# A change to a kernel

A Trainium2 kernel in raw Bass. Each change is traced through the code before it is run; then its result is given, and at the end why.

## The inputs

From the reference program:

~~~python
kernel_name = 'mk_metaformer_d2_conv_nchw96_09e4d5'
~~~

The reference program's inputs, by name, type and shape:

~~~text
x: float32 [2, 96, 256, 256]
L0_conv_qkv_w: float32 [288, 96]
L0_conv_qkv_b: float32 [288]
L0_conv_proj_w: float32 [96, 96]
L0_conv_proj_b: float32 [96]
L0_conv_rel_height: float32 [23, 16]
L0_conv_rel_width: float32 [23, 16]
L0_ffn_W1: float32 [384, 96]
L0_ffn_b1: float32 [384]
L0_ffn_W2: float32 [96, 384]
L0_ffn_b2: float32 [96]
L1_conv_f_w: float32 [96, 96]
L1_conv_f_b: float32 [96]
L1_conv_v_w: float32 [96, 96]
L1_conv_v_b: float32 [96]
L1_conv_proj_w: float32 [96, 96]
L1_conv_proj_b: float32 [96]
L1_conv_sim_alpha: float32 [1]
L1_conv_sim_beta: float32 [1]
L1_ffn_W1: float32 [384, 96]
L1_ffn_b1: float32 [384]
L1_ffn_W2: float32 [96, 384]
L1_ffn_b2: float32 [96]
~~~

## The kernel

This version passes the check below. Parts that the changes do not touch are left out, as marked.

~~~python
from collections import namedtuple
from contextlib import ExitStack
import numpy as np
import concourse.bass as bass
from concourse import mybir
ALU = mybir.AluOpType
ACT = mybir.ActivationFunctionType
AX = mybir.AxisListType
F32 = mybir.dt.float32
I32 = mybir.dt.int32
F16 = mybir.dt.float16
F8 = mybir.dt.float8e5
BATCH, C, SIDE = 2, 96, 256
FOLD = 2
QUADS = BATCH * FOLD * FOLD
QS_ = SIDE // FOLD
WS, HALO = 8, 2
KW = WS + 2 * HALO
NH, DH = 6, 16
NG = NH // 2
PADW = QS_ + 2 * HALO
STRIPS = QS_ // WS
NW = QS_ // WS
# ... lines 24 to 28 left out
COLUMN = FOLD * STRIPS
# ... lines 30 to 33 left out
TILES = NW // 2
HID = 4 * C
NK = HID // 128
E1, M1 = 4, 4
DC = C // E1
EM = E1 * M1
# ... lines 40 to 43 left out
MAGIC = float(0x5F3759DF)
N = QUADS * STRIPS
LAG_B = STRIPS + 2
# ... lines 47 to 52 stand in the diff
    def at(self, step, k):
        return step * self.count + (k + 1 - self.lag * self.count)
On = namedtuple("On", "ahead b1 b2 b c1 c2 c3 next_b next_c1 x2 reused")
def stage(n):
    return On(ahead=n + 1 < N, b1=n >= 1, b2=n >= 2, b=LAG_B <= n < LAG_B + N,
              c1=LAG_C <= n < LAG_C + N, c2=LAG_C < n <= LAG_C + N, c3=LAG_C + 1 < n <= LAG_C + N + 1,
              next_b=LAG_B <= n + 1 < LAG_B + N, next_c1=LAG_C <= n + 1 < LAG_C + N,
              x2=n + 2 < N, reused=n > LAG_B)
def build(nc, x, tok, consts, out, x2_kept, xn2_kept, sims_kept, top_xn, top_keys):
    with ExitStack() as ctx:
# ... lines 63 to 66 left out
        def semaphore(name):
# ... lines 68 to 76 left out
        queries = sb("queries", [128, NG, NW, 64])
# ... lines 78 to 105 left out
        h8 = sb("h8", [128, NK, 2, 512], F8)
# ... lines 107 to 111 left out
        w2q = [sb(f"w2q{i}", [128, NK, C], F8) for i in range(2)]
        b1e = sb("b1e", [128, NK], F8)
        b1q = [sb(f"b1q{i}", [128, NK]) for i in range(2)]
# ... lines 115 to 125 left out
        dots, cosines, sims, winners, ranks = (
            sb(name, [128, TILES * E1, M1]) for name in ("dots", "cosines", "sims", "winners", "ranks"))
# ... lines 128 to 134 left out
        h8c = sb("h8c", [128, NK, 2, 512], F8)
# ... lines 136 to 138 left out
        pool_parts = sb("pool_parts", [PROW, STRIPS, 2])
# ... lines 140 to 146 left out
        headmask = sb("headmask", [C, E1, M1])
        order = sb("order", [128, TILES * E1, M1])
# ... lines 149 to 152 left out
        centre = sb("centre", [C, M1])
        centre_sq = sb("centre_sq", [C, M1])
        centre_n = sb("centre_n", [C, M1])
        centre_b = sb("centre_b", [C, E1, M1])
        pooled_all = sb("pooled_all", [PROW, E1, M1])
        gathered = sb("gathered", [PROW, E1, M1])
# ... lines 159 to 162 left out
        agg = sb("agg", [C, E1, M1])
        mix_w = sb("mix_w", [128, 4, C])
        best = sb("best", [128, TILES * E1])
        simw = sb("simw", [128, TILES, SW])
        squares = [kst[0:C, TOP + c * CH:TOP + (c + 1) * CH] for c in range(3)]
# ... lines 168 to 173 stand in the diff
        feat_sq = later[:, a1 + TILES * 128:a1 + TILES * 128 + TILES * C].rearrange(
            "p (t c) -> p t c", c=C)
        probs_flat = probs[:, :, :, :].rearrange("p b i n -> p (b i n)")
        w1f = probs_flat[0:C, 0:HID]
        w2f = probs_flat[:, HID:HID + NK * C].rearrange("p (k c) -> p k c", k=NK)
        b2f = probs_flat[:, 2 * HID:2 * HID + C]
        b1f = probs_flat[:, 3 * HID:3 * HID + NK]
# ... lines 181 to 186 left out
        bank = [ctx.enter_context(nc.psum_tensor(f"bank{i}", [128, 512], F32)) for i in range(2)]
        work = bank
        scores_x = ctx.enter_context(nc.psum_tensor("scores_x", [128, 2, 512], F32))
        score = [scores_x[:, e, :] for e in range(2)]
# ... lines 191 to 219 left out
        s_ready = signal("s_ready", TILES)
        max_ready = signal("max_ready", TILES)
        s_shifted = signal("s_shifted", TILES)
# ... lines 223 to 252 left out
        y_evac = signal("y_evac", 2)
# ... lines 254 to 271 left out
        xc_loaded = semaphore("xc_loaded")
# ... lines 273 to 276 left out
        mixed = signal("mixed", 2, LAG_C)
# ... lines 278 to 282 left out
        zct_ready = signal("zct_ready", 2, LAG_C + 1)
        hc_ready = signal("hc_ready", 2 * NK, LAG_C + 1)
        hc_evac = signal("hc_evac", 2 * NK, LAG_C + 1)
# ... lines 286 to 291 left out
        out_stored = semaphore("out_stored")
# ... lines 293 to 300 left out
        gate = semaphore("gate")
# ... lines 302 to 308 left out
        def _(sp):
# ... lines 310 to 369 left out
            def load_keys(n):
# ... lines 371 to 374 left out
                sp.wait_ge(s_ready.sem, s_ready.at(n, 0))
# ... lines 376 to 381 left out
            def load_residual(n):
                sp.wait_ge(x1_ready.sem, x1_ready.at(n, 0))
                sp.sem_inc(gate, 1)
                sp.wait_ge(s_ready.sem, s_ready.at(n, 2))
# ... lines 386 to 393 left out
            def store_x2(n):
                sp.wait_ge(x2_ready.sem, x2_ready.at(n, 2))
                sp.sem_inc(gate, 1)
                sp.dma_start(x2_kept[n, :, :], x2[:, :, :].rearrange("p t c -> p (t c)")
                             ).then_inc(x2_stored, 16)
            def store_sims(n):
                sp.wait_ge(simw_ready.sem, simw_ready.at(n, 1))
                sp.sem_inc(gate, 1)
                sp.dma_start(sims_kept[n - LAG_B, :, :], simw[:, :, :].rearrange("p t e -> p (t e)")
                             ).then_inc(simw_stored, 16)
            def load_b(n, par, reused):
                if reused:
                    sp.wait_ge(gather_ready.sem, gather_ready.at(n - 2, 1))
                    sp.sem_inc(gate, 1)
                sp.wait_ge(xn2_stored, (n - LAG_B) * 16 + 16)
                sp.sem_inc(gate, 1)
                sp.dma_start(xn2b[par].rearrange("p t c -> p (t c)"), xn2_kept[n - LAG_B, :, :]
                             ).then_inc(b_loaded, 16)
# ... lines 412 to 418 left out
            def load_xc(n, par, reused):
                sp.wait_ge(x2_stored, (n - LAG_C) * 16 + 16)
                sp.sem_inc(gate, 1)
                if reused:
                    sp.wait_ge(out_stored, (n - LAG_C) * 16 - 16)
# ... lines 424 to 429 stand in the diff
                sp.dma_start(out[n - LAG_C - 2, :, :], xc[par].rearrange("p t c -> p (t c)")
                             ).then_inc(out_stored, 16)
            def strip(n, par, on, column=0):
# ... lines 433 to 437 left out
                if on.c3:
                    store_out(n, par)
                if on.x2:
                    load_x(n + 2)
                if on.c1:
                    load_xc(n, par, on.c3)
                if on.next_c1:
                    load_sims(n + 1)
                if on.next_b:
                    load_b(n + 1, 1 - par, on.reused)
                if on.b1:
                    store_x2(n - 1)
                if on.ahead:
# ... lines 451 to 465 stand in the diff
            load_x(-2)
            load_x(-1)
# ... lines 468 to 475 left out
            with sp.Fori(0, STRIPS - 1) as s:
                strip(s + 2, 0, stage(2))
            strip(LAG_B - 1, 1, stage(LAG_B - 1))
            for n in range(LAG_B, LAG_B + 2):
                strip(n, n % 2, stage(n))
            with sp.Fori(0, STRIPS // 2 - 3) as s:
                for par in range(2):
                    strip(2 * s + (LAG_B + 2 + par), par, stage(LAG_B + 2))
# ... lines 484 to 487 left out
            for j in range(2, STARTS + 1):
                first = max((j - 1) * COLUMN, LAG_C + 2)
                with sp.Fori(0, (j * COLUMN - 2 - first) // 2) as s:
# ... lines 491 to 495 left out
            for n in range(N - 2, N):
                strip(n, n % 2, stage(n))
# ... lines 498 to 513 stand in the diff
            sp.wait_ge(simw_stored, N * 16 + 16)
        @block.tensor
        def _(pe):
            mm = nc.tensor.matmul
            def setup():
                for sig in (mean_ready, var_ready, rstd_spread, k_ready, v_ready, q_ready, s_ready,
# ... lines 520 to 524 left out
                for i in range(n_wq):
                    if i >= 2:
                        pe.wait_ge(wq_stored, i - 1)
                    mm(work[i % 2][0:PROW, :], wqx[:, :], wq_m[:, i * 512:(i + 1) * 512],
# ... lines 529 to 531 left out
            def mean(n, c):
# ... lines 533 to 536 left out
                mm(work[c % 2][0:PROW, 0:CH], mean_w[:, :], x_flat[0:C, c * CH:(c + 1) * CH],
                   start=True, stop=True).then_inc(mean_ready.sem, 1)
            def variance(n, c, on=None):
                if c == 0 and on and on.b:
                    pe.wait_ge(ft_ready.sem, ft_ready.at(n - 1, 2))
                elif c == 0 and on and on.b1:
# ... lines 543 to 549 left out
            def spread(n, c):
# ... lines 551 to 558 left out
                for j in range(4):
                    t = 4 * c + j
                    last = nc.tensor.transpose(work[spread_bank[c]][0:C, j * VT:(j + 1) * VT],
                                               rs_x[0:VT, t:t + 1].to_broadcast([VT, C]), ident[0:VT, 0:VT])
                last.then_inc(rstd_spread.sem, 1)
            def make_keys(n, c):
                if c == 0:
                    pe.wait_ge(normed.sem, normed.at(n, 3))
                if c < 2:
                    if not isinstance(n, int) or n > 0:
                        pe.wait_ge(s_shifted.sem, s_shifted.at(n, 0))
                else:
                    pe.wait_ge(k_stored.sem, k_stored.at(n, c - 1))
                mm(score[c % 2][0:C, 0:CH], wk[0:PROW, :], xn_new[0:PROW, c * CH:(c + 1) * CH],
                   start=True, stop=True).then_inc(k_ready.sem, 1)
            def make_queries(n, i, on=None):
                p, g = i // NG, i % NG
                if i == 0:
                    pe.wait_ge(normed.sem, normed.at(n, 3))
                    pe.wait_ge(halo_ready.sem, halo_ready.at(n, 1))
                if i >= 2:
                    pe.wait_ge(q_stored.sem, q_stored.at(n, i - 1))
                if g == 0:
                    pe.wait_ge(xt_ready.sem, xt_ready.at(n, p + 1))
                dst = work[i % 2][:, :].rearrange("p (w y x) -> p w y x", y=WS, x=WS)
                rows = xn[0:PROW, HALO:HALO + WS, HALO:HALO + QS_].rearrange(
                    "p y (w r x) -> p r y w x", r=2, x=WS)[:, p]
                for j in range(WS):
                    for e in range(2):
                        mm(dst[64 * e:64 * e + 32, :, :, j], wq[0:PROW, p * WS + j, 2 * g + e, :],
                           xt[0:PROW, p, j, :, :], start=True, stop=True,
                           skip_group_check=True, tile_position=(0, 64 * e))
                        last = mm(dst[64 * e + 32:64 * e + 64, :, j, :], wq[0:PROW, 2 * WS + j, 2 * g + e, :],
                                  rows[:, j], start=True, stop=True,
                                  skip_group_check=True, tile_position=(0, 64 * e + 32))
                last.then_inc(q_ready.sem, 1)
# ... lines 595 to 609 left out
            def attend(n, k, on):
                ahead, b1, b2 = on.ahead, on.b1, on.b2
                def scores(p):
# ... lines 613 to 616 left out
                    else:
                        pe.wait_ge(s_shifted.sem, s_shifted.at(n, p))
# ... lines 619 to 628 left out
                    last.then_inc(s_ready.sem, 1)
                def flip(p, e):
                    pe.wait_ge(s_shifted.sem, s_shifted.at(n, p + 1))
# ... lines 632 to 639 left out
                    if b1 and p == 5:
                        pe.wait_ge(y_evac.sem, y_evac.at(n - 1, 1 + e))
                    if on.c2 and p in (6, 7):
                        pe.wait_ge(hc_evac.sem, hc_evac.at(n, 2 * p - 11 + e))
# ... lines 644 to 705 left out
                for p in range(TILES):
                    if p + 1 < TILES:
                        scores(p + 1)
                    if p == 0:
                        if on.c3:
                            pe.wait_ge(hc_evac.sem, hc_evac.at(n - 1, 6))
                        if on.c2:
                            pe.wait_ge(mixed.sem, mixed.at(n - 1, 2))
# ... lines 714 to 727 left out
                    if p == 4:
# ... lines 729 to 731 left out
                        if on.c2:
                            pe.wait_ge(zct_ready.sem, zct_ready.at(n, 2))
# ... lines 734 to 737 left out
                    if p == 5:
                        pe.wait_ge(v_stored.sem, v_stored.at(n, 6))
                        make_values(n, 3, work)
# ... lines 741 to 753 left out
                    if p == 0:
                        if ahead:
                            mean(n + 1, 1)
                        if on.c3:
                            pe.wait_ge(exp_ready.sem, exp_ready.at(n, 2))
                            output_c(n, 0)
                            output_c(n, 1)
# ... lines 761 to 772 left out
                    if p == 3 and on.c2:
# ... lines 774 to 777 left out
                    if p == 4 and on.c1:
# ... lines 779 to 798 left out
                    if on.c2 and p in (5, 6, 7):
                        pe.wait_ge(exp_ready.sem, exp_ready.at(n, 2 * p + 2))
                        hidden_c(n, 2 * p - 10)
# ... lines 802 to 809 stand in the diff
                        pe.wait_ge(hc_evac.sem, hc_evac.at(n, 5))
                    mix(n, 0, fill)
                if ahead:
                    make_queries(n + 1, 2)
                flip_heads(1)
                if ahead:
                    make_queries(n + 1, 3)
                if on.c1:
                    if on.c2:
                        pe.wait_ge(hc_evac.sem, hc_evac.at(n, 6))
                    mix(n, 1, fill)
                project(1)
                if ahead:
                    make_queries(n + 1, 4)
                    make_queries(n + 1, 5)
# ... lines 825 to 839 left out
            def hidden(f, i):
                u, k = i // NK, i % NK
# ... lines 842 to 852 left out
            def output(f, u):
                pe.wait_ge(h_quant.sem, h_quant.at(f, NK * (u + 1)))
                pe.wait_ge(y_evac.sem, y_evac.at(f, 0))
                pe.wait_ge(h_evac.sem, h_evac.at(f, 2 * NK))
                pe.sem_inc(gate, 1)
                for j in range(4):
                    for k in range(NK):
                        last = mm(fill[u][:, j * C:(j + 1) * C],
                                  h8[:, k, u, j * 128:(j + 1) * 128], w2q[0][:, k, :],
                                  start=(k == 0), stop=(k == NK - 1))
# ... lines 863 to 869 left out
            def flip_features(n, u, par):
                if u == 0:
                    pe.wait_ge(b_loaded, (n - LAG_B) * 16 + 16)
# ... lines 873 to 878 left out
            def features(n, u):
                pe.wait_ge(ft_ready.sem, ft_ready.at(n, u + 1))
                for j in range(4):
                    last = mm(work[u][:, j * (C + EM):(j + 1) * (C + EM)], xn2_t[:, 4 * u + j, :],
# ... lines 883 to 903 left out
            def mix(n, u, dst):
                pe.wait_ge(st_ready.sem, st_ready.at(n, 1))
                mm(dst[u][:, 0:4 * C], simw_t[:, u, :], mix_w[:, :, :].rearrange("p t c -> p (t c)"),
                   start=True, stop=True).then_inc(mix_ready.sem, 1)
            def flip_zc(n, u):
                pe.wait_ge(zc_ready.sem, zc_ready.at(n, u + 1))
                pe.sem_inc(gate, 1)
                for j in range(4):
                    last = mm(work[u][0:C, j * 128:(j + 1) * 128], z8c[:, 4 * u + j, :], ident8[:, :],
                              start=True, stop=True)
                last.then_inc(zct_flip.sem, 1)
            def hidden_c(n, i):
                u, k = i // NK, i % NK
                if k == 0:
                    pe.wait_ge(zct_ready.sem, zct_ready.at(n, u + 1))
                pe.wait_ge(hc_evac.sem, hc_evac.at(n, max(i - 1, 0)))
                pe.sem_inc(gate, 1)
                mm(hidden_bank[i % 2], w1q[1][:, k * 128:(k + 1) * 128], z8ct[:, u, :],
                   start=True, stop=True).then_inc(hc_ready.sem, 1)
            def output_c(n, u):
                pe.wait_ge(hc_quant.sem, hc_quant.at(n - 1, NK * (u + 1)))
                pe.sem_inc(gate, 1)
                for j in range(4):
                    for k in range(NK):
                        last = mm(fill[u][:, j * C:(j + 1) * C],
                                  h8c[:, k, u, j * 128:(j + 1) * 128], w2q[1][:, k, :],
                                  start=(k == 0), stop=(k == NK - 1))
                last.then_inc(yc_ready.sem, 1)
            def strip(n, k, on):
                attend(n, k, on)
                if not on.ahead:
                    pe.wait_ge(hc_evac.sem, hc_evac.at(n, 6))
                    pe.wait_ge(mixed.sem, mixed.at(n, 2))
# ... lines 937 to 939 left out
                    for i in range(2 * NK):
                        hidden(n, i)
                    output(n, 0)
                    output(n, 1)
                    pe.wait_ge(gather_added.sem, gather_added.at(n, 1))
# ... lines 945 to 955 stand in the diff
                    flip_features(n, 0, k % 2)
# ... lines 957 to 967 stand in the diff
                    flip_zc(n, 0)
                    flip_zc(n, 1)
                    if on.c3:
# ... lines 971 to 981 stand in the diff
                flat = gathered[:, :, :].rearrange("p e m -> p (e m)")
                if centres:
# ... lines 984 to 987 left out
                else:
                    pe.wait_ge(st_ready.sem, st_ready.at(n, 0))
                    pe.wait_ge(mixed.sem, mixed.at(n, 0))
                if centres:
                    mm(misc[0:C, 0:M1], wft[:, :], pooled[:, :, :].rearrange("p a b -> p (a b)"),
                       start=True, stop=True).then_inc(centre_pe.sem, 1)
                if mixing:
                    pe.wait_ge(gather_added.sem, gather_added.at(n - 1, 1))
                    mm(work[0][0:PROW, 256:256 + EM], sums_em[:, :], sel16[:, :], start=True, stop=True
                       ).then_inc(agg_pe.sem, 1)
                    pe.wait_ge(agg_dve.sem, agg_dve.at(r, 1))
                    mm(work[0][0:C, 0:EM], wvt1[:, :], flat, start=True, stop=True)
                    mm(work[0][0:C, 32:32 + EM], sel96[:, :], flat, start=True, stop=True
                       ).then_inc(agg_pe.sem, 1)
                if centres:
                    pe.wait_ge(centre_dve.sem, centre_dve.at(r, 3))
                    mm(misc[0:C, 8:8 + M1], block24[:, :], centre_sq[:, :],
                       start=True, stop=True).then_inc(centre_pe.sem, 1)
                if mixing:
                    pe.wait_ge(agg_dve.sem, agg_dve.at(r, 4))
                    for j in range(4):
                        last = mm(work[0][SW * j:SW * j + EM, 64:64 + C],
# ... lines 1010 to 1034 left out
            for i in range(6):
                make_queries(0, i)
            for n in range(2):
                strip(n, None, stage(n))
            for r in range(3):
                if r >= 1:
                    edge(r, 16 * r + 2, True, r >= 2, stage(16 * r + 2))
                for k in range(STRIPS):
                    strip(STRIPS * r + 2 + k, k, stage(STRIPS * r + 2 + k))
            with pe.Fori(3, 7) as r:
                edge(r, r * STRIPS + 2, True, True, stage(3 * STRIPS + 2))
                for k in range(STRIPS):
                    strip(r * STRIPS + (2 + k), k, stage(3 * STRIPS + 2 + k))
            for r in range(7, 10):
                edge(r, STRIPS * r + 2, r < 9, True, stage(STRIPS * r + 2))
                for k in range(STRIPS):
# ... lines 1051 to 1053 left out
                    else:
                        drain(n, k, stage(n))
            for n in range(N + LAG_C, N + LAG_C + 2):
                drain(n, 0, stage(n))
        @block.scalar
        def _(act):
# ... lines 1060 to 1083 left out
            def store_queries(n, i):
                p, g = i // NG, i % NG
                act.wait_ge(q_ready.sem, q_ready.at(n, i + 1))
                run(queries[:, g, p:NW:2, :], work[i % 2][:, :].rearrange("p (w t) -> p w t", t=64),
                    ACT.Copy).then_inc(q_stored.sem, 1)
# ... lines 1089 to 1102 left out
            def attend(n, on):
# ... lines 1104 to 1110 left out
                for p in range(TILES):
# ... lines 1112 to 1122 left out
                    if p == 4:
                        store_values(n, 2, work)
                    if p == 5:
                        store_values(n, 3, work)
# ... lines 1127 to 1136 left out
                    if p == 0:
                        if on.c3:
                            output_c(n, 0)
                            output_c(n, 1)
# ... lines 1141 to 1154 left out
                    if p == 3:
                        if on.c2:
# ... lines 1157 to 1163 left out
                    if p == 4:
# ... lines 1165 to 1167 left out
                        if on.c1:
# ... lines 1169 to 1175 left out
                    if on.c2 and p in (5, 6, 7):
                        hidden_c(n, 2 * p - 10)
                        hidden_c(n, 2 * p - 9)
                    if p == 6 and on.b:
                        similarity(n)
                    if on.c2 and p in (6, 7):
# ... lines 1182 to 1189 stand in the diff
                    store_queries(n + 1, 2)
                    store_queries(n + 1, 3)
                    store_queries(n + 1, 4)
                if on.c2:
                    quantise_c(n, 4)
                    quantise_c(n, 5)
                if ahead:
                    store_queries(n + 1, 5)
# ... lines 1198 to 1205 left out
            def quantise(f, i):
# ... lines 1207 to 1209 left out
                run(h8[:, i % NK, i // NK, :], h16[:, i % 4, :], ACT.Copy, saturate=False
                    ).then_inc(h_quant.sem, 1)
            def output(f, u):
                act.wait_ge(y_ready.sem, y_ready.at(f, u + 1))
                act.wait_ge(x2_ready.sem, x2_ready.at(f, 0))
                run(y16[:, u, :, :], fill[u][:, 0:4 * C].rearrange("p (t c) -> p t c", c=C),
                    ACT.Copy).then_inc(y_evac.sem, 1)
            def ffn(f):
                for u in range(2):
                    store_z(f, u)
                for i in range(2 * NK):
# ... lines 1221 to 1223 left out
                quantise(f, 2 * NK - 1)
# ... lines 1225 to 1231 left out
            def square_features(n, u):
                act.wait_ge(feat_ready.sem, feat_ready.at(n, u + 1))
                act.wait_ge(norm2_ready.sem, norm2_ready.at(n, 0))
                run(feat_sq[:, 4 * u:4 * u + 4, :],
                    work[u][:, 0:4 * (C + EM)].rearrange("p (t c) -> p t c", c=C + EM)[:, :, 0:C],
# ... lines 1237 to 1245 left out
            def store_zc(n, u):
                act.wait_ge(zct_flip.sem, zct_flip.at(n, u + 1))
                act.sem_inc(gate, 1)
                run(z8ct[:, u, :], work[u][0:C, :], ACT.Copy, saturate=False).then_inc(zct_ready.sem, 1)
            def hidden_c(n, i):
                act.wait_ge(hc_ready.sem, hc_ready.at(n, i + 1))
                act.wait_ge(hc_quant.sem, hc_quant.at(n, max(i - 3, 0)))
                run(h16c[:, i % 4, :], hidden_bank[i % 2], ACT.Copy).then_inc(hc_evac.sem, 1)
            def quantise_c(n, i):
                act.wait_ge(hc_biased.sem, hc_biased.at(n, i + 1))
                act.wait_ge(yc_ready.sem, yc_ready.at(n + 1, 0))
                act.sem_inc(gate, 1)
                run(h8c[:, i % NK, i // NK, :], h16c[:, i % 4, :], ACT.Copy, saturate=False
                    ).then_inc(hc_quant.sem, 1)
            def output_c(n, u):
                act.wait_ge(yc_ready.sem, yc_ready.at(n, u + 1))
                act.wait_ge(xc_ready.sem, xc_ready.at(n, 0))
                run(y16c[:, u, :, :], fill[u][:, 0:4 * C].rearrange("p (t c) -> p t c", c=C),
                    ACT.Copy).then_inc(yc_evac.sem, 1)
            def strip(n, on):
                attend(n, on)
# ... lines 1267 to 1275 stand in the diff
                if on.c1:
                    store_sims(n)
# ... lines 1278 to 1283 stand in the diff
                if on.b:
                    similarity(n)
# ... lines 1286 to 1293 stand in the diff
                for c in range(3):
                    square(n, c)
                for c in range(3):
                    store_keys(n, c)
            for i in range(6):
                store_queries(0, i)
            for n in range(2):
                strip(n, stage(n))
            with act.Fori(0, STRIPS) as s:
                strip(s + 2, stage(2))
            with act.Fori(0, STRIPS) as s:
                strip(s + LAG_B, stage(LAG_B))
            strip(LAG_C, stage(LAG_C))
            strip(LAG_C + 1, stage(LAG_C + 1))
            with act.Fori(0, N - 1 - (LAG_C + 2)) as s:
                strip(s + (LAG_C + 2), stage(LAG_C + 2))
            strip(N - 1, stage(N - 1))
            with act.Fori(0, LAG_B) as s:
                drain(s + N, stage(N))
            with act.Fori(0, LAG_C - LAG_B) as s:
                drain(s + (N + LAG_B), stage(N + LAG_B))
            drain(N + LAG_C, stage(N + LAG_C))
            drain(N + LAG_C + 1, stage(N + LAG_C + 1))
        @block.vector
        def _(dve):
# ... lines 1319 to 1398 left out
            def normalise_x(n, c):
                dve.wait_ge(rstd_spread.sem, rstd_spread.at(n, c + 1))
                V.tensor_tensor(xn_new[0:C, c * CH:(c + 1) * CH],
                                xn_new[0:C, c * CH:(c + 1) * CH],
                                work[spread_bank[c]][0:C, 0:CH], ALU.mult).then_inc(normed.sem, 1)
            def attend(n, on, par, slot):
# ... lines 1405 to 1425 left out
                for p in range(TILES):
                    dve.wait_ge(s_ready.sem, s_ready.at(n, p + 1))
# ... lines 1428 to 1436 left out
                    V.tensor_tensor(shifted[:, p % 2, :, :].rearrange("p (e g) k -> p e g k", e=2),
                                    sc[:, :, :, 0:MAIN],
                                    maxes[:, p % 2, :, :, None].to_broadcast([128, 2, NG, MAIN]),
                                    ALU.subtract).then_inc(s_shifted.sem, 1)
# ... lines 1441 to 1573 left out
            def output(f, u):
                dve.wait_ge(y_evac.sem, y_evac.at(f, u + 1))
                V.tensor_tensor(y16[:, u, :, :], y16[:, u, :, :],
                                b2q[0][:, None, :].to_broadcast([128, 4, C]), ALU.add
# ... lines 1578 to 1596 left out
            def strip(n, on, slot, par=0):
                attend(n, on, par, slot)
                if not on.ahead:
# ... lines 1600 to 1602 left out
                    for i in range(2 * NK):
# ... lines 1604 to 1610 left out
                    dve.drain().then_inc(newton_l, 1)
# ... lines 1612 to 1615 left out
                    V.tensor_copy(pool_parts[:, STRIPS - 2:STRIPS, :], pv[0:PROW, SUMS:SUMS + 4].rearrange(
                        "p (a b) -> p a b", a=2))
            def compare(n, u):
                dve.wait_ge(feat_ready.sem, feat_ready.at(n, u + 1))
                dve.wait_ge(fsq_ready.sem, fsq_ready.at(n, u + 1))
                V.tensor_copy(dots[:, 16 * u:16 * u + 16, :].rearrange("p (t e) m -> p t (e m)", e=E1),
                              work[u][:, 0:4 * (C + EM)].rearrange("p (t c) -> p t c", c=C + EM)
# ... lines 1623 to 1632 left out
            def lone_root(n):
                rsqrt(rs_b_chain, n, 128, TILES * E1, newton_d, 0,
                      [(0, TILES * E1, rs_b_chain[3][:, 0:32], newton_n)])
            def cosine(n):
                dve.wait_ge(newton_n.sem, newton_n.at(n, 1))
# ... lines 1638 to 1646 stand in the diff
                V.reciprocal(sims[:, :, :], ranks[:, :, :]).then_inc(best_step.sem, 1)
                dve.wait_ge(best_step.sem, best_step.at(n, 2))
                V.tensor_reduce(best[:, :], sims[:, :, :], AX.X, ALU.max).then_inc(best_step.sem, 1)
# ... lines 1650 to 1655 stand in the diff
                dve.wait_ge(best_step.sem, best_step.at(n, 5))
                V.tensor_reduce(best[:, :], ranks[:, :, :], AX.X, ALU.max).then_inc(best_step.sem, 1)
                dve.wait_ge(best_step.sem, best_step.at(n, 6))
                V.tensor_tensor(winners[:, :, :], ranks[:, :, :], best_at(), ALU.is_equal
                                ).then_inc(best_step.sem, 1)
                dve.wait_ge(best_step.sem, best_step.at(n, 7))
                dve.wait_ge(simw_stored, (n - LAG_B) * 16 + 16)
                dve.wait_ge(gather_ready.sem, gather_ready.at(n, 0))
                V.tensor_tensor(simw[:, :, 0:EM], winners[:, :, :].rearrange("p (t e) m -> p t (e m)", e=E1),
                                sims[:, :, :].rearrange("p (t e) m -> p t (e m)", e=E1), ALU.mult
                                ).then_inc(simw_ready.sem, 1)
# ... lines 1667 to 1670 left out
            def mix(n, u, par, src):
                dve.wait_ge(mix_ready.sem, mix_ready.at(n, u + 1))
                dve.wait_ge(xc_loaded, (n - LAG_C) * 16 + 16)
                V.tensor_tensor(xc[par][:, 4 * u:4 * u + 4, :], xc[par][:, 4 * u:4 * u + 4, :],
                                src[u][:, 0:4 * C].rearrange("p (t c) -> p t c", c=C), ALU.add
                                ).then_inc(mixed.sem, 1)
            def stats_c(n, par):
                dve.wait_ge(mixed.sem, mixed.at(n - 1, 2))
                for t in range(TILES):
                    last = V.bn_stats(bn6_z[:, t, :], xc[par][:, t, :])
                last.then_inc(c_bn.sem, 1)
                dve.wait_ge(c_bn.sem, c_bn.at(n, 1))
                dve.sem_inc(gate, 1)
                for t in range(TILES):
                    last = V.bn_aggr(mv_z[:, t, :], bn6_z[:, t, :])
                last.then_inc(c_bn.sem, 1)
# ... lines 1687 to 1693 left out
            def normalise_c(n, par):
                dve.wait_ge(rstd_z.sem, rstd_z.at(n, 1))
                dve.wait_ge(zct_flip.sem, zct_flip.at(n, 0))
                dve.sem_inc(gate, 1)
                for t in range(TILES):
                    last = V.tensor_scalar(z8c[:, t, :], xc[par][:, t, :], mv_z[:, t, 0:1],
                                           rs_c_chain[3][:, t:t + 1], ALU.subtract, ALU.mult, saturate=False)
                    if t % 4 == 3:
                        last.then_inc(zc_ready.sem, 1)
            def hidden_c(n, i):
                dve.wait_ge(hc_evac.sem, hc_evac.at(n, i + 1))
                V.tensor_scalar(h16c[:, i % 4, :], h16c[:, i % 4, :],
                                b1q[1][:, i % NK:i % NK + 1], 0.0, ALU.add, ALU.max
                                ).then_inc(hc_biased.sem, 1)
            def output_c(n, u, par):
                dve.wait_ge(yc_evac.sem, yc_evac.at(n, u + 1))
                V.tensor_tensor(y16c[:, u, :, :], y16c[:, u, :, :],
                                b2q[1][:, None, :].to_broadcast([128, 4, C]), ALU.add
                                ).then_inc(yc_biased.sem, 1)
# ... lines 1713 to 1721 stand in the diff
                    squares_sum(n, 0)
                    squares_sum(n, 1)
                    dve.wait_ge(c_bn.sem, c_bn.at(n, 2))
                    V.tensor_scalar(rs_b_chain[0][:, 32:32 + TILES], mv_z[:, :, 1], 1e-5, None, ALU.add)
                    lengths(n)
                    rsqrt(rs_b_chain, n, 128, 32 + TILES, newton_d, 0,
                          [(0, TILES * E1, rs_b_chain[3][:, 0:32], newton_n),
                           (32, TILES, rs_c_chain[3][:, :], rstd_z)])
# ... lines 1730 to 1750 stand in the diff
                    V.tensor_reduce(pooled[:, :, :], pool_parts[:, :, :].rearrange(
                        "p (r s) c -> p r c s", s=STRIPS // 2), AX.X, ALU.add).then_inc(centre_dve.sem, 1)
                if centres:
                    dve.wait_ge(centre_pe.sem, centre_pe.at(r, 1))
                    V.tensor_copy(centre[:, :], misc[0:C, 0:M1]).then_inc(centre_dve.sem, 1)
# ... lines 1756 to 1758 left out
                if mixing:
                    dve.wait_ge(agg_pe.sem, agg_pe.at(r, 1))
                    V.memset(sums_em[:, :], 0.0)
                    V.tensor_tensor(gathered[:, :, :].rearrange("p e m -> p (e m)"),
                                    pooled_all[:, :, :].rearrange("p e m -> p (e m)"),
                                    work[0][0:PROW, 256:256 + EM], ALU.add).then_inc(agg_dve.sem, 1)
                    dve.wait_ge(agg_pe.sem, agg_pe.at(r, 2))
                    V.reciprocal(agg_r[:, :], work[0][0:C, 32:32 + EM]).then_inc(agg_dve.sem, 1)
                    dve.wait_ge(agg_dve.sem, agg_dve.at(r, 2))
                    V.tensor_tensor(agg_a[:, :], agg_r[:, :], work[0][0:C, 0:EM], ALU.mult
                                    ).then_inc(agg_dve.sem, 1)
                    dve.wait_ge(agg_dve.sem, agg_dve.at(r, 3))
                    V.tensor_tensor(agg[:, :, :], agg_a[:, :].rearrange("p (e m) -> p e m", e=E1),
                                    headmask[:, :, :], ALU.mult).then_inc(agg_dve.sem, 1)
                if centres:
                    dve.wait_ge(centre_pe.sem, centre_pe.at(r, 2))
                    V.tensor_scalar(rs_b_chain[0][0:C, 0:M1], misc[0:C, 8:8 + M1], 1e-24, None, ALU.max
                                    ).then_inc(centre_dve.sem, 1)
                if mixing:
                    dve.wait_ge(agg_pe.sem, agg_pe.at(r, 3))
                    for j in range(4):
                        last = V.tensor_copy(mix_w[SW * j:SW * j + EM, j, :],
                                             work[0][SW * j:SW * j + EM, 64:64 + C])
                    last.then_inc(agg_dve.sem, 1)
                if centres:
                    dve.wait_ge(centre_dve.sem, centre_dve.at(r, 4))
                    root = rs_b_chain[3][0:C, 0:M1]
                    rsqrt(rs_b_chain, r, C, M1, newton_q, 0, [(0, M1, root, newton_q)])
# ... lines 1787 to 1790 left out
                    V.tensor_tensor(centre_b[:, :, :], headmask[:, :, :],
                                    centre_n[:, None, :].to_broadcast([C, E1, M1]), ALU.mult
# ... lines 1793 to 1795 left out
                    V.tensor_copy(pooled_all[:, :, :], pooled[:, :, :].rearrange(
                        "p (o a) b -> p o (a b)", o=1).to_broadcast([PROW, E1, M1])
# ... lines 1798 to 1811 left out
            for k in range(STRIPS):
                strip(k + 2, stage(2), k)
            edge(1, LAG_B, True, False)
            for k in range(STRIPS):
                strip(k + LAG_B, stage(LAG_B), k)
            edge(2, LAG_C, True, True)
            for k in range(STRIPS):
                strip(LAG_C + k, stage(LAG_C + k), k, k % 2)
            with dve.Fori(3, 7) as r:
                edge(r, r * STRIPS + 2, True, True)
                for k in range(STRIPS):
                    strip(r * STRIPS + (2 + k), stage(LAG_C + 2), k, k % 2)
# ... lines 1824 to 1841 stand in the diff
            def setup():
                for sig in (halo_ready, win_ready, rest_ready, xt_ready, v_masked, xn2_ready, xn2_summed):
                    pool.sem_inc(sig.sem, 1)
# ... lines 1845 to 1865 left out
            def repeat_rest(n, i):
# ... lines 1867 to 1870 left out
                P.tensor_copy(win_rest[:, i % 2, :, :].rearrange("p w (i k) -> p w i k", i=NH),
                              win_xn[:, 4 * i:4 * i + 4, None, MAIN:NKEY].to_broadcast(
                                  [PROW, 4, NH, REST])).then_inc(rest_ready.sem, 1)
            def mask_values(n, i):
                pool.wait_ge(v_stored.sem, v_stored.at(n, 2 * i + 2))
                pool.sem_inc(gate, 1)
                P.tensor_tensor(vrest[:, 4 * i:4 * i + 4, :, 0:DH], vstage[:, i % 2, :, :, :],
                                vmask[:, None, :, None].to_broadcast([C, 4, NH, DH]), ALU.mult
# ... lines 1879 to 1913 left out
            def output_c(n, u, par):
                pool.wait_ge(yc_evac.sem, yc_evac.at(n, u + 1))
                pool.sem_inc(gate, 1)
                P.tensor_tensor(y16c[:, u, :, :], y16c[:, u, :, :],
                                b2q[1][:, None, :].to_broadcast([128, 4, C]), ALU.add
                                ).then_inc(yc_biased.sem, 1)
                pool.wait_ge(yc_biased.sem, yc_biased.at(n, u + 1))
                pool.sem_inc(gate, 1)
                P.tensor_tensor(xc[par][:, 4 * u:4 * u + 4, :], xc[par][:, 4 * u:4 * u + 4, :],
                                y16c[:, u, :, :], ALU.add).then_inc(xc_ready.sem, 1)
            def strip(n, on, column=0):
# ... lines 1925 to 1928 left out
                elif on.ahead:
# ... lines 1930 to 1944 left out
            for j in range(1, STARTS + 1):
                with pool.Fori(max((j - 1) * COLUMN, 3), j * COLUMN - 1) as n:
                    strip(n, stage(3))
                if j < STARTS:
                    strip(j * COLUMN - 1, stage(3), j)
# ... lines 1950 to 1959 stand in the diff
    big = np.zeros((BATCH, PROW, SIDE + 2 * HALO, SIDE + 2 * HALO), f)
    big[:, :C, HALO:-HALO, HALO:-HALO] = x
    big[:, C, HALO:-HALO, HALO:-HALO] = 1.0
    xs = np.empty((QUADS, STRIPS, PROW, WS, PADW), f)
    xq = np.empty((QUADS, C, QS_, QS_), f)
    for q in range(QUADS):
        b, c, r = q // 4, (q // 2) % 2, q % 2
        xq[q] = x[b, :, r * QS_:(r + 1) * QS_, c * QS_:(c + 1) * QS_]
        for t in range(STRIPS):
# ... lines 1969 to 1986 left out
        at = ((h % 2) * NG + h // 2) * DH
        for par in range(2):
# ... lines 1989 to 2065 left out
~~~

## The check

Each version is built for the chip and then run in the instruction-level simulator with its race detector on. The run must end, and the outputs must be finite and agree with the reference within bounds. A version can fail by a data race, a semaphore race, a deadlock, NaN or inf, wrong values, a read of memory that it has not written, or a refusal by the build. The simulator fills memory that was never written with NaN and refuses most reads of bytes that still belong to an earlier tile.

## Change 1, to the kernel above

~~~diff
--- before.py
+++ after.py
@@ -47,6 +47,8 @@
 LAG_C = 2 * STRIPS + 2
 SUMS = 4 * NH * VC
 GATHERED = SUMS + 4
+def slot(n):
+    return (n + 2) % 4 if n >= N else n % 2
 class Signal:
     def __init__(self, sem, count, lag):
         self.sem, self.count, self.lag = sem, count, lag
@@ -168,6 +170,9 @@
         a0, a1 = 2 * TILES * C, 2 * TILES * C + 2 * TILES * PROW
         xc = [later[:, i * TILES * C:(i + 1) * TILES * C].rearrange("p (t c) -> p t c", c=C)
               for i in range(2)]
+        late = queries[:, :, :, :].rearrange("p g w n -> p (g w n)")
+        xc += [late[:, i * TILES * C:(i + 1) * TILES * C].rearrange("p (t c) -> p t c", c=C)
+               for i in range(2)]
         xn2b = [later[:, a0 + i * TILES * PROW:a0 + (i + 1) * TILES * PROW].rearrange(
             "p (t c) -> p t c", c=PROW) for i in range(2)]
         xn2_t = later[0:PROW, a1:a1 + TILES * 128].rearrange("p (t n) -> p t n", n=128)
@@ -424,6 +429,11 @@
                     sp.sem_inc(gate, 1)
                 sp.dma_start(xc[par].rearrange("p t c -> p (t c)"), x2_kept[n - LAG_C, :, :]
                              ).then_inc(xc_loaded, 16)
+            def load_late(n, at):
+                sp.wait_ge(out_stored, (n - LAG_C) * 16 - 48)
+                sp.sem_inc(gate, 1)
+                sp.dma_start(xc[at].rearrange("p t c -> p (t c)"), x2_kept[n - LAG_C, :, :]
+                             ).then_inc(xc_loaded, 16)
             def store_out(n, par):
                 sp.wait_ge(xc_ready.sem, xc_ready.at(n, 2))
                 sp.sem_inc(gate, 1)
@@ -451,15 +461,14 @@
                     load_keys(n + 1)
                 if on.b:
                     store_sims(n)
-            def drain(n, par, on):
-                if on.c3:
-                    store_out(n, par)
-                if on.c1:
-                    load_xc(n, par, True)
+            def drain(n, k, on):
                 if on.next_c1:
+                    load_late(n + 1, slot(N + k + 1))
                     load_sims(n + 1)
                 if on.next_b:
-                    load_b(n + 1, 1 - par, True)
+                    load_b(n + 1, 1 - k % 2, True)
+                if on.c3:
+                    store_out(n, slot(N + k + 2))
                 if on.b:
                     store_sims(n)
             sp.sem_inc(simw_stored, 16)
@@ -498,16 +507,19 @@
             store_xn2(N - 2)
             store_x2(N - 1)
             store_xn2(N - 1)
-            with sp.Fori(0, STRIPS // 2) as s:
-                for par in range(2):
-                    drain(2 * s + (N + par), par, stage(N))
+            sp.wait_ge(s_ready.sem, s_ready.at(N - 1, TILES))
+            sp.sem_inc(gate, 1)
+            load_late(N, slot(N))
+            with sp.Fori(0, STRIPS // 4) as s:
+                for k in range(4):
+                    drain(4 * s + (N + k), k, stage(N))
             for n in range(N + STRIPS, N + LAG_B):
-                drain(n, n % 2, stage(n))
-            with sp.Fori(0, STRIPS // 2 - 1) as s:
-                for par in range(2):
-                    drain(2 * s + (N + LAG_B + par), par, stage(N + LAG_B))
-            for n in range(N + LAG_C - 2, N + LAG_C + 2):
-                drain(n, n % 2, stage(n))
+                drain(n, n % 4, stage(n))
+            with sp.Fori(0, STRIPS // 4 - 1) as s:
+                for k in range(4):
+                    drain(4 * s + (N + LAG_B + k), (LAG_B + k) % 4, stage(N + LAG_B))
+            for n in range(N + LAG_C - 4, N + LAG_C + 2):
+                drain(n, n % 4, stage(n))
             sp.wait_ge(out_stored, N * 16)
             sp.wait_ge(xn2_stored, N * 16)
             sp.wait_ge(x2_stored, N * 16)
@@ -802,8 +814,8 @@
                         hidden_c(n, 2 * p - 9)
                 weigh(TILES - 1)
                 if ahead:
+                    make_queries(n + 1, 0)
                     make_keys(n + 1, 2)
-                    make_queries(n + 1, 0)
                     make_queries(n + 1, 1)
                 if on.c1:
                     if on.c2:
@@ -945,11 +957,6 @@
                     pool(n - 1)
                     pool(n, SUMS + 2)
             def drain(n, k, on):
-                if on.c3:
-                    pe.wait_ge(hc_evac.sem, hc_evac.at(n, 0))
-                    pe.wait_ge(y_evac.sem, y_evac.at(N, 0))
-                    output_c(n, 0)
-                    output_c(n, 1)
                 if on.b:
                     pe.wait_ge(st_ready.sem, st_ready.at(n, 0))
                     pe.wait_ge(zt_ready.sem, zt_ready.at(N, 0))
@@ -957,11 +964,21 @@
                     flip_features(n, 1, k % 2)
                 if on.c1:
                     flip_sims(n, on)
-                if on.c2:
-                    pe.wait_ge(mixed.sem, mixed.at(n, 0))
+                pe.wait_ge(mixed.sem, mixed.at(min(n, N + LAG_C), 0))
                 if on.b:
                     features(n, 0)
                     features(n, 1)
+                if on.c1:
+                    if n == N:
+                        pe.wait_ge(s_shifted.sem, s_shifted.at(N - 1, TILES))
+                    mix(n, 0, score)
+                    mix(n, 1, score)
+                if on.c3:
+                    pe.wait_ge(hc_evac.sem, hc_evac.at(n, 0))
+                    pe.wait_ge(y_evac.sem, y_evac.at(N, 0))
+                    output_c(n, 0)
+                    output_c(n, 1)
+                if on.b:
                     pe.wait_ge(fsq_ready.sem, fsq_ready.at(n, 2))
                     pe.wait_ge(dots_ready.sem, dots_ready.at(n, 2))
                 if on.c2:
@@ -971,11 +988,6 @@
                         pe.wait_ge(yc_evac.sem, yc_evac.at(n, 2))
                     for i in range(2 * NK):
                         hidden_c(n, i)
-                if on.c1:
-                    if on.c2:
-                        pe.wait_ge(zct_ready.sem, zct_ready.at(n, 2))
-                    mix(n, 0, work)
-                    mix(n, 1, work)
                 if on.b:
                     gather(n, k % 2)
             def edge(r, n, centres, mixing, on):
@@ -1182,8 +1194,8 @@
                         quantise_c(n, 2 * p - 12)
                         quantise_c(n, 2 * p - 11)
                 if ahead:
+                    store_queries(n + 1, 0)
                     store_keys(n + 1, 2)
-                    store_queries(n + 1, 0)
                     store_queries(n + 1, 1)
                 heads(1)
                 if ahead:
@@ -1267,9 +1279,6 @@
                 if not on.ahead:
                     ffn(n)
             def drain(n, on):
-                if on.c3:
-                    output_c(n, 0)
-                    output_c(n, 1)
                 if on.b:
                     flip_features(n, 0)
                     flip_features(n, 1)
@@ -1278,6 +1287,9 @@
                 if on.b:
                     square_features(n, 0)
                     square_features(n, 1)
+                if on.c3:
+                    output_c(n, 0)
+                    output_c(n, 1)
                 if on.c2:
                     store_zc(n, 0)
                     store_zc(n, 1)
@@ -1286,8 +1298,9 @@
                 if on.c2:
                     for i in range(2 * NK):
                         hidden_c(n, i)
-                        if i >= 1:
-                            quantise_c(n, i - 1)
+                        if i >= 2:
+                            quantise_c(n, i - 2)
+                    quantise_c(n, 2 * NK - 2)
                     quantise_c(n, 2 * NK - 1)
             setup()
             for n in (-2, -1, 0):
@@ -1638,9 +1651,12 @@
                 V.tensor_tensor(cosines[:, :, :], dots[:, :, :],
                                 rs_b_chain[3][:, 0:32, None].to_broadcast([128, TILES * E1, M1]), ALU.mult
                                 ).then_inc(cos_ready.sem, 1)
+            def best_at():
+                return best[:, :, None].to_broadcast([128, TILES * E1, M1])
             def best_of(n):
-                def best_at():
-                    return best[:, :, None].to_broadcast([128, TILES * E1, M1])
+                best_first(n)
+                best_rest(n)
+            def best_first(n):
                 dve.wait_ge(exp_n_ready.sem, exp_n_ready.at(n, 1))
                 V.tensor_scalar(ranks[:, :, :], sims[:, :, :], 1.0, None, ALU.add).then_inc(best_step.sem, 1)
                 dve.wait_ge(best_step.sem, best_step.at(n, 1))
@@ -1650,6 +1666,7 @@
                 dve.wait_ge(best_step.sem, best_step.at(n, 3))
                 V.tensor_tensor(winners[:, :, :], sims[:, :, :], best_at(), ALU.is_equal
                                 ).then_inc(best_step.sem, 1)
+            def best_rest(n):
                 dve.wait_ge(best_step.sem, best_step.at(n, 4))
                 V.tensor_tensor(ranks[:, :, :], winners[:, :, :], order[:, :, :], ALU.mult
                                 ).then_inc(best_step.sem, 1)
@@ -1713,9 +1730,7 @@
                 dve.wait_ge(yc_biased.sem, yc_biased.at(n, u + 1))
                 V.tensor_tensor(xc[par][:, 4 * u:4 * u + 4, :], xc[par][:, 4 * u:4 * u + 4, :],
                                 y16c[:, u, :, :], ALU.add).then_inc(xc_ready.sem, 1)
-            def drain(n, on, par):
-                if on.c2:
-                    stats_c(n, 1 - par)
+            def drain(n, on, k):
                 if on.b:
                     compare(n, 0)
                     compare(n, 1)
@@ -1730,21 +1745,29 @@
                 elif on.c2:
                     rsqrt_c(n)
                 if on.c2:
-                    normalise_c(n, 1 - par)
+                    normalise_c(n, slot(N + k + 3))
                 if on.b:
                     cosine(n)
+                if on.c1:
+                    mix(n, 0, slot(N + k), score)
+                    mix(n, 1, slot(N + k), score)
                 if on.c2:
-                    for i in range(NK):
-                        hidden_c(n, i)
+                    hidden_c(n, 0)
+                    hidden_c(n, 1)
                 if on.b:
-                    best_of(n)
+                    best_first(n)
+                elif on.c1:
+                    stats_c(n + 1, slot(N + k))
                 if on.c2:
-                    for i in range(NK, 2 * NK):
-                        hidden_c(n, i)
-                if on.c1:
-                    mix(n, 0, par, work)
-                    mix(n, 1, par, work)
+                    hidden_c(n, 2)
+                    hidden_c(n, 3)
                 if on.b:
+                    best_rest(n)
+                if on.c2:
+                    hidden_c(n, 4)
+                    hidden_c(n, 5)
+                if on.b:
+                    stats_c(n + 1, slot(N + k))
                     add_gathered(n)
             def edge(r, n, centres, mixing):
                 if centres:
@@ -1824,18 +1847,19 @@
             edge(7, 7 * STRIPS + 2, True, True)
             for k in range(STRIPS - 2):
                 strip(7 * STRIPS + 2 + k, stage(7 * STRIPS + 2 + k), k, k % 2)
+            stats_c(N, 1)
             drain(N, stage(N), 0)
             drain(N + 1, stage(N + 1), 1)
             edge(8, N + 2, True, True)
-            with dve.Fori(0, STRIPS // 2) as s:
-                for par in range(2):
-                    drain(2 * s + (N + 2 + par), stage(N + 2), par)
+            with dve.Fori(0, STRIPS // 4) as s:
+                for k in range(4):
+                    drain(4 * s + (N + 2 + k), stage(N + 2), (2 + k) % 4)
             edge(9, N + LAG_B, False, True)
-            with dve.Fori(0, STRIPS // 2) as s:
-                for par in range(2):
-                    drain(2 * s + (N + LAG_B + par), stage(N + LAG_B), par)
-            drain(N + LAG_C, stage(N + LAG_C), 0)
-            drain(N + LAG_C + 1, stage(N + LAG_C + 1), 1)
+            with dve.Fori(0, STRIPS // 4) as s:
+                for k in range(4):
+                    drain(4 * s + (N + LAG_B + k), stage(N + LAG_B), (LAG_B + k) % 4)
+            drain(N + LAG_C, stage(N + LAG_C), LAG_C % 4)
+            drain(N + LAG_C + 1, stage(N + LAG_C + 1), (LAG_C + 1) % 4)
         @block.gpsimd
         def _(pool):
             P = nc.gpsimd
@@ -1950,10 +1974,10 @@
             strip(N - 1, stage(N - 1))
             normalise_stream(N - 2)
             normalise_stream(N - 1)
-            with pool.Fori(0, (LAG_C + 2) // 2) as s:
-                for par in range(2):
+            with pool.Fori(0, (LAG_C + 2) // 4) as s:
+                for k in range(4):
                     for u in range(2):
-                        output_c(2 * s + (N + par), u, par)
+                        output_c(4 * s + (N + k), u, slot(N + k + 2))
 def lay_out(a):
     f = np.float32
     x = a["x"]
~~~

### Trace

1. The hunks in order.
 - `slot(n)`: `(n + 2) % 4` from N on, `n % 2` before.
 - `xc` gains entries 2 and 3, views of `queries`.
 - New `load_late` on the SP queue: `out_stored`, `xc_loaded`, `x2_kept`.
 - SP `drain` prefetches n+1 and stores later. The SP loops go by four, with a wait on `s_ready` before them.
 - PE, ACT: `make_queries(n+1,0)` and its store move ahead of key chunk 2.
 - PE `drain`: `mix` moves to the `score` banks, before `output_c`, and the `mixed` wait is unconditional.
 - ACT `drain`: `output_c` moves and `quantise_c` lags by two.
 - DVE: `best_of` is split, `stats_c(n+1)` runs early, `mix` reads `score`, loops go by four.
 - Pool loop by four.

2. Sizes. STRIPS = 16, N = 128, LAG_B = 18, LAG_C = 34, TILES = 8, C = 96, NK = 3. `queries` has 3·16·64 = 3072 elements per partition, and the two new slots use 2·768 = 1536. They fit, and every partition exists. No new allocation is made.

3. Do the slots agree across engines?
 - n=128, k=0: the load for 129 goes to `slot(129)` = 3; the store uses `slot(130)` = 0, where item 126 lies; normalise uses `slot(131)` = 1, item 127; mix uses `slot(128)` = 2.
 - n=131, k=3: load `slot(132)` = 2, store `slot(133)` = 3 (item 129), normalise `slot(134)` = 0 (item 130).
 - n=146, k=(18)%4=2: mix `slot(130)` = 0, and slot(146) = 148%4 = 0.
 - Pool uses `slot(N + k + 2)` for item n−2, as the store does.
 All agree.

4. Trip counts. SP: 128..143, then 144 and 145, then three trips of four, 146..157, then 158..163. DVE: 128, 129, 130..145, 146..161, 162, 163. Pool: 36/4 = 9 trips. Each covers all 36 drains. PE calls with Python integers (`range(7, 10)`), so `n == N` and `min` are resolved at build.

5. Is `queries` free when `load_late(N)` writes it? The wait is `s_ready.at(N - 1, TILES)` = 127·8+9 = 1025, the final value with the setup increment. Scores are the PE reads of queries, and each follows its ACT store. Closed by that wait.

6. Is a slot free at reload? `load_late(n+1)` waits for (n+1−34)·16−48 = (n−36)·16. Stores issued so far end with `store_out(n-1)`, index n−37, thus n−36 stores. It waits for every issued store, so no later store can fill the count. The previous occupant is item n−3, exactly the last stored. Its `xc_ready` follows the final Pool write; earlier DVE reads precede `zc_ready`. Closed.

7. Does the load see its source in DRAM? `load_xc` had `sp.wait_ge(x2_stored, (n - LAG_C) * 16 + 16)`; `load_late` has none. Item 128 reads x2_kept[94], and item 161 reads x2_kept[127], written by `store_x2(N - 1)`. Earlier stores are likely covered where the x2 tile is reused, but those lines are left out. For row 127 the only related waits are `load_b(145)` on `xn2_stored` = 128·16, whose store is issued on SP after `store_x2(N - 1)`, and the final x2_stored wait. The Trainium skill's DMA page says that one queue does not order the writes of two DMAs. On the chip this chain is thus not a proof. If the detector takes same-queue completions in order, the `xn2_stored` wait covers it. This stays open.

8. Is `xc_loaded` ambiguous? Load n+1 can be issued before DVE passes `xc_loaded` for n. In the old drain, `load_xc(n)` waited on `store_out(n)`, reached through `hc_quant(n-1)`, which precedes DVE `mix(n-1)`. From the printed lines, nothing ordered load n−1 landing there either. That version passes, so either same-queue loads are taken in order, or an unseen wait (in `load_sims`, for instance) orders them. The first reading would also close step 7.

9. `score` banks. At n=128 PE waits for `s_shifted.at(127, 8)` = 1025, the last DVE subtraction. Later, `mixed.at(n,0)` = 2(n−34)+1 means every earlier mix was read. At n=163 `min` gives 162, value 257, the final count (1+2·128). Could `flip_features` use these banks? Its lines are left out; `variance` waits for `ft_ready`, which points to a bank shared with variance instead. Nothing printed gives a conflict.

10. `fill` and `work`. `output_c(128)` writes fill after `mixed.at(128,0)`, so strip 127's mix has been read. Later hidden matmuls that share banks wait for `yc_evac`. `flip_zc` writes `work` after `fsq_ready` and `dots_ready`; `features(n+1)` comes after `hidden_c(n,3)`, which waits for `zct_ready.at(n,2)`. Closed.

11. Statistics. `stats_c(N,1)` makes item 127's; drain n makes `stats_c(n+1)` for item n after `mixed.at(n,2)`. Does it overwrite `mv_z` early? `normalise_c(n)` is ahead of it in DVE order, and before `bn_aggr` writes `mv_z`, `stats_c` waits for `c_bn` from its last `bn_stats`, which is issued after that reader. The last call is in drain 161, and 162 uses it. Exactly one per step: `on.b` and `elif on.c1` paths are exclusive.

12. Hidden ring. `hidden_c(5)` on ACT waits for quantise up to index 1 (`at(n, 2)`), issued after hidden 3. Tail: quantise 4 and 5. DVE does indices 0 to 5 across three pairs, all six. No cycle.

13. Cycle over engines in drain n. ACT: flips, sims, squares, then `output_c`. PE: flips, features, mix, `output_c`, then waits for fsq and dots. DVE: compare, root, normalise, cosine, mix, hidden. `zct_flip.at(n,0)` concerns n−1. SP: `load_late(n+1)` needs only store n−1, and xc n was requested in drain n−1. The graph closes without a loop.

14. Query move. PE chunk 0 waits for `normed.at(n+1,3)`, which follows the DVE reads of the spread banks. ACT stores query 0 before key 2, matching PE. Key 2 still waits for `k_stored.at(n+1,1)`, the store of key 0, which is earlier in ACT's order. A halo that waited for keys 2 would hang, but no printed line shows one.

15. Weighing. Slots, counts, banks and engine orders close. The riskiest new access is the read of x2_kept[127] without its own wait. It is covered only by the `xn2_stored` wait of `load_b`, if completions within the SP queue count as ordered, as the old `xc_loaded` use suggests. A pass is somewhat likelier; the alternative is a DRAM race on x2_kept.

Verdict before the run: it passes the check (chance of passing: 62 in 100).

### Result

The version failed with a semaphore race.

~~~text
SemaphoreRace: DVE (I-109087) waits for semaphore $175 xc_loaded >= 1520, which can be met by SP (I-1994) (incremented it to 1520) and also by SP (I-2014) (incremented it to 1536): on hardware the wait may pass after either.
~~~

## Trying a fix

DVE's wait for `xc_loaded` >= 1520 is `mix(128)`: (128 - 34) * 16 + 16. SP's increment to 1520 is `load_late(N)`, and the one to 1536 is `load_late(129)` in `drain(128)`, which the change moved a step ahead. Step 8 saw that early issue but let it pass. Before load 129 SP waits only for `out_stored` >= 1472; neither load 128's landing nor DVE's wait comes first. A repair can order each load after the previous landing, so `load_late` is the place. `load_b(n + 1)`, moved ahead of `store_out(n)`, needs the same wait on `b_loaded`. `load_late` also lost `load_xc`'s wait on `x2_stored`, the gap of step 7; queue order does not supply it.

~~~diff
--- before.py
+++ after.py
@@ -431,4 +431,8 @@
                              ).then_inc(xc_loaded, 16)
             def load_late(n, at):
+                sp.wait_ge(x2_stored, (n - LAG_C) * 16 + 16)
+                sp.sem_inc(gate, 1)
+                sp.wait_ge(xc_loaded, (n - LAG_C) * 16)
+                sp.sem_inc(gate, 1)
                 sp.wait_ge(out_stored, (n - LAG_C) * 16 - 48)
                 sp.sem_inc(gate, 1)
@@ -467,4 +471,6 @@
                     load_sims(n + 1)
                 if on.next_b:
+                    sp.wait_ge(b_loaded, (n + 1 - LAG_B) * 16)
+                    sp.sem_inc(gate, 1)
                     load_b(n + 1, 1 - k % 2, True)
                 if on.c3:
~~~

`load_late(129)` now waits for 95 * 16 = 1520, so its increment to 1536 follows those that DVE counts. The first call waits for 1504, reached by `load_xc(127)`. Every awaited transfer is already issued on SP, so no cycle arises, and no memory is added. The left-out `load_sims` may hold a similar slip, and the moved `stats_c` and `mix` may hide a second fault. A pass is somewhat likelier. Chance of passing: 66 in 100.

The patched version passed the check.

The pass confirms the order between successive `xc` loads; the patched version was not run on a chip. The patch cures the race and keeps the prefetch, but two `xc` loads can no longer be in flight together. That `load_b(n + 1)` "needs the same wait" is not shown: no message named `b_loaded`, and neither that wait nor the one on `x2_stored` was tested alone. The `load_b` calls in `strip` passed the check without it. In the patched drains the waits of `load_late(n + 1)`, which come before `load_b(n + 1)`, likely cover `load_b(n)` already. For n = 128 the awaited load 128, and from n = 129 on the awaited `store_out(n - 1)`, is issued after `load_b(n)`.

## Why change 1 failed

A wait for at least a count tolerates an uncounted increment when that increment is ordered after the wait or after the increments that the wait counted; here the one to 1536 was ordered after neither. The DMA page of the Trainium skill gives the chip's side: early engine completions of a later DMA can fill a shared count, so `mix` could read `xc` slot 2 before item 128 has fully landed.

Before the change, `load_xc(n)` waited for the full count of `store_out(n)`, which was issued after load n - 1. A completion increment lands after earlier writes of its DMA engine, so that wait likely covered load n - 1, if both transfers use the same engines. The change issues `load_late(N)` and load 129 with no store between them, which takes this cover away for that pair. From `drain(129)` on, the awaited `store_out(n - 1)` again follows the previous load.

The trace in hindsight. Step 8 met the fault and let it go. It wrote that "Load n+1 can be issued before DVE passes `xc_loaded` for n", then settled on "either same-queue loads are taken in order, or an unseen wait". The first is an assumption that the DMA page denies. The second overlooked what a printed wait gives: the old `load_xc` waited on `out_stored` for a store issued after the previous load. Step 6 counted the stores of the new wait but used them only to free the slot. Asking which loads precede the last awaited store would have exposed the first two late loads.

Step 7 rightly left the `x2_kept` read open. It omitted that the semaphore write is strongly ordered behind earlier writes of the same DMA engine, so the full `xn2_stored` count would cover the x2 store if both use the same engines. The shape of the xn2 store is not printed. Its words "the only related waits" were also wrong: `load_late(161)` waits for the full count of `store_out(159)`, which is issued after `store_x2(N - 1)` and covers it under the same condition. The patched version makes the read safe by its own `x2_stored` wait, but the failure was not about that read, which step 15 had ranked as the riskiest.

To carry over. When a change prefetches a DMA one step earlier on a semaphore that counts a stream, check that each load is issued either after the consumer's wait for the previous load or after that load's full count has arrived. A wait that frees the destination slot does not by itself establish this; check the first loads of the new order too.
